# A change to a kernel

A Trainium2 kernel in Tile for eight cores. Each change is traced through the code before it is run; then its result is given, and at the end why.

## The inputs

From the reference program:

~~~python
kernel_name = 'mk_adj_resnorm_d1_adj_r2_e8f7cf'
~~~

The reference program's inputs, by name, type and shape, before any split over the cores:

~~~text
x: bfloat16 [32, 256, 384]
adj: bfloat16 [32, 256, 256]
L0_gnn_wq: bfloat16 [384, 384]
L0_gnn_bq: bfloat16 [384]
L0_gnn_wk: bfloat16 [384, 384]
L0_gnn_bk: bfloat16 [384]
L0_gnn_wv: bfloat16 [384, 384]
L0_gnn_bv: bfloat16 [384]
L0_gnn_wo: bfloat16 [384, 384]
L0_gnn_bo: bfloat16 [384]
L0_gnn_w1: bfloat16 [384, 1536]
L0_gnn_b1: bfloat16 [1536]
L0_gnn_w2: bfloat16 [1536, 384]
L0_gnn_b2: bfloat16 [384]
L0_gnn_alpha1: bfloat16 [384]
L0_gnn_gamma1: bfloat16 [384]
L0_gnn_alpha2: bfloat16 [384]
L0_gnn_gamma2: bfloat16 [384]
~~~

## The kernel

This version passes the check below.

~~~python
import concourse.bass as bass
from concourse import mybir
from concourse.libnrt import PhysicalAddress, get_fabric, logical_to_physical_core_id
BF = mybir.dt.bfloat16
F32 = mybir.dt.float32
ACT = mybir.ActivationFunctionType
ALU = mybir.AluOpType
NB, T, D, H, DH, F = 4, 256, 384, 8, 48, 1536
TOK = NB * T
SCALE = DH ** -0.5
def input_shard_spec():
    c = ("core_a", "core_b", "hbm")
    return {"x": (c, None, None), "adj": (c, None, None)}
def kernel(tc, ins, outs):
    nc = tc.nc
    out = outs[0]
    g = {k[7:]: v for k, v in ins.items() if k.startswith("L0_gnn_")}
    x, adj = ins["x"], ins["adj"]
    xf = x[:, :, :].rearrange("b t d -> (b t) d")
    with (
        tc.sbuf_pool(name="const", bufs=1) as cp,
        tc.sbuf_pool(name="work", bufs=2) as wp,
        tc.psum_pool(name="psA", bufs=2) as psA,
        tc.psum_pool(name="psB", bufs=2) as psB,
        tc.psum_pool(name="psT", bufs=2) as psT,
    ):
        xt = cp.tile([128, 8, D], BF, name="xt")
        wqk = wp.tile([128, 2, 3, D], BF, name="wqk", tag="pT")
        wq, wk = wqk[:, 0], wqk[:, 1]
        wv = cp.tile([128, 3, D], BF, name="wv")
        wo = cp.tile([128, 3, D], BF, name="wo")
        w1 = cp.tile([128, 3, F], BF, name="w1")
        w2 = cp.tile([128, 12, D], BF, name="w2")
        ad = wp.tile([128, NB, 2, T], BF, name="ad", tag="pT")
        R = cp.tile([32, 128], BF, name="R")
        ident = cp.tile([128, 128], BF, name="ident")
        ones = cp.tile([128, 128], BF, name="ones")
        wqp = cp.tile([128, 3, H, 64], BF, name="wqp")
        wkp = cp.tile([128, 3, H, 64], BF, name="wkp")
        va = cp.tile([128, 8, H, 50], BF, name="va")
        mhalf = cp.tile([128, 2], F32, name="mhalf")
        kw = {k: g[k][:, :].rearrange("(c p) f -> p c f", p=128) for k in ("wq", "wk", "wv", "wo", "w1", "w2")}
        xk = xf.rearrange("(n p) d -> p n d", p=128)
        nc.gpsimd.memset(ones[:], 1.0)
        nc.vector.memset(R[:], 0.0)
        nc.scalar.dma_start(out=wq, in_=kw["wq"])
        nc.sync.dma_start(out=xt[:, 0:4], in_=xk[:, 0:4])
        nc.scalar.dma_start(out=wk, in_=kw["wk"])
        nc.gpsimd.affine_select(out=ident[:], in_=ones[:], compare_op=ALU.is_equal, fill=0.0,
                                base=0, pattern=[[-1, 128]], channel_multiplier=1)
        for i, v_ in enumerate(("bq", "bk")):
            nc.gpsimd.dma_start(out=R[4 * i:4 * i + 4, :].rearrange("q (j e) -> q j e", j=2)[:, :, 0:DH],
                                in_=g[v_][:].rearrange("(q j d) -> q j d", q=4, j=2))
        for (v_, a, n) in (("bv", 8, 3), ("gamma1", 11, 3), ("b1", 14, 12)):
            nc.gpsimd.dma_start(out=R[a:a + n, :], in_=g[v_][:].rearrange("(n p) -> n p", p=128))
        nc.sync.dma_start(out=wv[:], in_=kw["wv"])
        nc.sync.dma_start(out=ad[:], in_=adj[:, :, :].rearrange("b (n p) k -> p b n k", p=128))
        nc.sync.dma_start(out=xt[:, 4:8], in_=xk[:, 4:8])
        nc.sync.dma_start(out=wo[:], in_=kw["wo"])
        rows = {}
        def load_row(v_):
            t_ = cp.tile([128, D], BF, name="r_" + v_)
            nc.sync.dma_start(out=t_[:], in_=g[v_][:].unsqueeze(0).broadcast_to([128, D]))
            rows[v_] = t_
        for v_ in ("bo", "alpha1", "gamma1", "b2"):
            load_row(v_)
        nc.sync.dma_start(out=w1[:], in_=kw["w1"])
        for v_ in ("alpha2", "gamma2"):
            load_row(v_)
        nc.sync.dma_start(out=w2[:], in_=kw["w2"])
        nc.vector.memset(wqp[:, :, :, DH:64], 0.0)
        nc.vector.memset(wkp[:, :, :, DH:64], 0.0)
        nc.vector.memset(va[:, :, :, DH:DH + 1], 1.0)
        nc.vector.memset(mhalf[:], -0.5)
        nc.vector.tensor_copy(wqp[:, :, :, 0:DH], wq.rearrange("p c (h e) -> p c h e", h=H))
        nc.vector.tensor_copy(wkp[:, :, :, 0:DH], wk.rearrange("p c (h e) -> p c h e", h=H))
        ptr = psT.tile([128, 32], BF, name="tp")
        nc.tensor.transpose(ptr[:], R[:], ident[0:32, 0:32])
        cols = cp.tile([128, 32], F32, name="cols")
        nc.vector.tensor_copy(cols[:], ptr[:])
        colb = cp.tile([128, 32], BF, name="colb")
        nc.vector.tensor_copy(colb[:], ptr[:])
        bqs = cp.tile([128, 4], F32, name="bqs")
        nc.vector.tensor_scalar(bqs[:], cols[:, 0:4], SCALE, None, ALU.mult)
        bvb = cp.tile([128, 3, 128], BF, name="bvb")
        nc.vector.tensor_copy(bvb[:], colb[:, 8:11].unsqueeze(2).broadcast_to([128, 3, 128]))
        qT = wp.tile([128, 4, TOK], BF, name="qT", tag="hT")
        kT = wp.tile([128, 4, TOK], BF, name="kT", tag="hT")
        ea = [cp.tile([128, 2, T], BF, name=f"ea{b}") for b in range(NB)]
        sums = cp.tile([128, 8, H], F32, name="sums")
        xT = [cp.tile([128, 3, 512], BF, name=f"xT{i}") for i in range(2)]
        x1T = [cp.tile([128, 3, 512], BF, name=f"x1T{i}") for i in range(2)]
        x1b = [cp.tile([128, D], BF, name=f"x1b{i}") for i in range(8)]
        xb = [cp.tile([128, D], BF, name=f"xb{i}") for i in range(8)]
        xg = [cp.tile([128, D], BF, name=f"xg{i}") for i in range(8)]
        every = cp.tile([128, 64, D], BF, name="every")
        mine = cp.tile([128, 8, D], BF, name="mine")
        rbo = cp.tile([128, D], BF, name="rbo")
        g1b = cp.tile([128, D], BF, name="g1b")
        def rstd(ssq, n, scale, eps):
            v_ = wp.tile([128, n], F32, name="rv")
            nc.gpsimd.tensor_scalar(v_[:], ssq, scale, eps, ALU.mult, ALU.add)
            r_ = wp.tile([128, n], F32, name="rr")
            nc.gpsimd.tensor_tensor(r_[:], v_[:], mhalf[:, 0:n], ALU.pow)
            return r_
        def x_transpose(n):
            pt = psT.tile([128, 3, 128], BF, name="tp")
            for c in range(3):
                nc.tensor.transpose(pt[:, c, :], xt[:, n, c * 128:(c + 1) * 128], ident[:])
            dst = xT[n // 4][:, :, (n % 4) * 128:(n % 4 + 1) * 128]
            if n % 2:
                nc.scalar.copy(dst, pt[:])
            else:
                nc.vector.tensor_copy(dst, pt[:])
        def adj_transpose(b):
            pa = psT.tile([128, 2, 2, 128], BF, name="tp")
            for kt in range(2):
                for qt in range(2):
                    nc.tensor.transpose(pa[:, kt, qt, :], ad[:, b, qt, kt * 128:(kt + 1) * 128], ident[:])
            nc.scalar.activation(ea[b][:], pa[:].rearrange("p k n t -> p k (n t)"), ACT.Exp)
        def qk(hf, pr):
            ts = slice(hf * 512, (hf + 1) * 512)
            ps = psA.tile([128, 2, 512], F32, name="s")
            for i, w_ in enumerate((wqp, wkp)):
                for c in range(3):
                    nc.tensor.matmul(ps[:, i, :], w_[:, c, 2 * pr:2 * pr + 2, :].rearrange("p h e -> p (h e)"),
                                     xT[hf][:, c, :], start=(c == 0), stop=(c == 2))
            nc.scalar.activation(qT[:, pr, ts], ps[:, 0, :], ACT.Identity, bias=bqs[:, pr:pr + 1], scale=SCALE)
            nc.vector.tensor_scalar(kT[:, pr, ts], ps[:, 1, :], cols[:, 4 + pr:5 + pr], None, ALU.add)
        def vproj(n):
            ps = psB.tile([128, D], F32, name="mm")
            for c in range(3):
                nc.tensor.matmul(ps[:], xT[n // 4][:, c, (n % 4) * 128:(n % 4 + 1) * 128], wv[:, c, :],
                                 start=(c == 0), stop=(c == 2))
            nc.vector.tensor_copy(va[:, n, :, 0:DH], ps[:].rearrange("p (h e) -> p h e", h=H))
        pTs = {}
        def scores(b, pr):
            if pr == 0:
                pTs[b] = wp.tile([128, H, 2, T], BF, name="pT", tag="pT")
            ps = psA.tile([128, 2, 512], F32, name="s")
            for kt in range(2):
                for j in range(2):
                    nc.tensor.matmul(ps[:, j, kt * 256:(kt + 1) * 256],
                                     kT[64 * j:64 * j + 64, pr, b * T + kt * 128: b * T + kt * 128 + 128],
                                     qT[64 * j:64 * j + 64, pr, b * T:(b + 1) * T], start=True, stop=True)
            e_ = wp.tile([128, 2, 512], BF, name="e_")
            nc.scalar.activation(e_[:], ps[:], ACT.Exp)
            nc.vector.tensor_tensor(pTs[b][:, 2 * pr:2 * pr + 2].rearrange("p j k t -> p j (k t)"), e_[:],
                                    ea[b][:].rearrange("p k t -> p (k t)").unsqueeze(1).broadcast_to([128, 2, 512]),
                                    ALU.mult)
        ctxs, xns = {}, {}
        def pv(n):
            b, qt = n // 2, n % 2
            pc = psB.tile([128, H, 49], F32, name="mm")
            for h in range(H):
                for kt in range(2):
                    nc.tensor.matmul(pc[:, h, :], pTs[b][:, h, kt, qt * 128:(qt + 1) * 128],
                                     va[:, 2 * b + kt, h, 0:49], start=(kt == 0), stop=(kt == 1))
            nc.vector.tensor_copy(sums[:, n, :], pc[:, :, 48])
            rs = wp.tile([128, H], F32, name="rs")
            nc.vector.reciprocal(rs[:], sums[:, n, :])
            ctxs[n] = wp.tile([128, H, DH], BF, name="ctx")
            nc.vector.tensor_tensor(ctxs[n][:], pc[:, :, 0:DH], rs[:].unsqueeze(2).broadcast_to([128, H, DH]), ALU.mult)
        def ctx_transpose(n):
            pt = psT.tile([128, 3, 128], BF, name="tp")
            c2 = ctxs[n][:].rearrange("p h e -> p (h e)")
            for c in range(3):
                nc.tensor.transpose(pt[:, c, :], c2[:, c * 128:(c + 1) * 128], ident[:])
            ctxs[n] = wp.tile([128, 3, 128], BF, name="ctxT")
            nc.scalar.copy(ctxs[n][:], pt[:])
        def wo_norm(n):
            po = psB.tile([128, D], F32, name="mm")
            for c in range(3):
                nc.tensor.matmul(po[:], ctxs[n][:, c, :], wo[:, c, :], start=(c == 0), stop=(c == 2))
            y = wp.tile([128, D], F32, name="y")
            nc.vector.tensor_tensor(y[:], po[:], xb[n][:], ALU.add)
            sq = wp.tile([128, D], BF, name="sq")
            ssq = wp.tile([128, 1], F32, name="ssq")
            nc.scalar.activation(sq[:], y[:], ACT.Square, accum_out=ssq[:])
            r_ = rstd(ssq[:], 1, 1.0 / D, 1e-6)
            xns[n] = wp.tile([128, D], BF, name="xn")
            nc.vector.scalar_tensor_tensor(xns[n][:], y[:], r_[:], rows["alpha1"][:], ALU.mult, ALU.mult)
            nc.gpsimd.tensor_tensor(x1b[n][:], xns[n][:], g1b[:], ALU.add)
        def x1_transpose(n):
            pt = psT.tile([128, 3, 128], BF, name="tp")
            for c in range(3):
                nc.tensor.transpose(pt[:, c, :], xns[n][:, c * 128:(c + 1) * 128], ident[:])
            nc.vector.tensor_tensor(x1T[n // 4][:, :, (n % 4) * 128:(n % 4 + 1) * 128], pt[:],
                                    cols[:, 11:14].unsqueeze(2).broadcast_to([128, 3, 128]), ALU.add)
        hTs = {}
        def ff1(hf, m2):
            if m2 == 0:
                hTs[hf] = wp.tile([128, 12, 512], BF, name="hT", tag="hT")
            ps = psA.tile([128, 2, 512], F32, name="s")
            for j in range(2):
                m = 2 * m2 + j
                for c in range(3):
                    nc.tensor.matmul(ps[:, j, :], w1[:, c, m * 128:(m + 1) * 128], x1T[hf][:, c, :],
                                     start=(c == 0), stop=(c == 2))
                nc.scalar.activation(hTs[hf][:, m, :], ps[:, j, :], ACT.Silu, bias=cols[:, 14 + m:15 + m])
        def residual_g(n):
            nc.gpsimd.tensor_tensor(xg[n][:], xt[:, n], rows["gamma2"][:], ALU.add)
        def ff2(n):
            hf, i = n // 4, n % 4
            pz = psB.tile([128, D], F32, name="mm")
            for m in range(12):
                nc.tensor.matmul(pz[:], hTs[hf][:, m, i * 128:(i + 1) * 128], w2[:, m, :], start=(m == 0), stop=(m == 11))
            y2 = wp.tile([128, D], F32, name="y2")
            nc.vector.tensor_tensor(y2[:], pz[:], x1b[n][:], ALU.add)
            sq = wp.tile([128, D], BF, name="sq")
            ssq = wp.tile([128, 1], F32, name="ssq")
            nc.scalar.activation(sq[:], y2[:], ACT.Square, accum_out=ssq[:])
            r_ = rstd(ssq[:], 1, 1.0 / D, 1e-6)
            v1 = wp.tile([128, D], F32, name="v1")
            nc.vector.tensor_tensor(v1[:], y2[:], rows["alpha2"][:], ALU.mult)
            v = wp.tile([128, D], F32, name="v")
            nc.vector.scalar_tensor_tensor(v[:], v1[:], r_[:], xg[n][:], ALU.mult, ALU.add)
            st = wp.tile([128, 6], F32, name="st")
            nc.vector.bn_stats(st[:], v[:])
            mv = wp.tile([128, 2], F32, name="mv")
            nc.vector.bn_aggr(mv[:], st[:])
            r2 = rstd(mv[:, 1:2], 1, 1.0, 1e-5)
            nc.vector.tensor_scalar(mine[:, n, :], v[:], mv[:, 0:1], r2[:], ALU.subtract, ALU.mult)
        def row_const():
            pr_ = psB.tile([128, D], F32, name="mm")
            for c in range(3):
                nc.tensor.matmul(pr_[:], bvb[:, c, :], wo[:, c, :], start=(c == 0), stop=(c == 2))
            nc.vector.tensor_tensor(rbo[:], pr_[:], rows["bo"][:], ALU.add)
            nc.gpsimd.tensor_tensor(g1b[:], rows["gamma1"][:], rows["b2"][:], ALU.add)
        def residual_b(n):
            nc.gpsimd.tensor_tensor(xb[n][:], xt[:, n], rbo[:], ALU.add)
        steps = """
        XT0 XT1 XT2 XT3 QK00 AT0 QK01 S00 QK02 S01 AT1 QK03 S02 VP0 S03 VP1 S10 VP2 S11 VP3 S12 AT2 AT3 S13
        RC RB0 RB1 XT4 XT5 PV0 XT6 PV1 XT7 QK10 CT0 CT1 RB2 RB3 QK11 WO0 S20 WO1 QK12 PV2 S21 PV3 XN0 QK13 XN1
        RB4 RB5 S22 CT2 CT3 VP4 S23 WO2 VP5 WO3 S30 VP6 VP7 S31 RB6 RB7 XN2 S32 XN3 PV4 S33 PV5
        FA00 CT4 CT5 FA01 WO4 WO5 PV6 FA02 PV7 RG0 RG1 XN4 FA03 XN5 CT6 CT7 FA04 WO6 FA05 WO7 RG2 RG3 FB0 XN6 FB1
        XN7 RG4 RG5 FB2 FB3 RG6 RG7 FA10 FA11 FA12 FA13 FA14 FA15 FB4 FB5 FB6 FB7
        """.split()
        call = dict(XT=x_transpose, AT=adj_transpose, QK=qk, S=scores, VP=vproj, PV=pv, CT=ctx_transpose, WO=wo_norm,
                    XN=x1_transpose, FA=ff1, FB=ff2, RC=row_const, RB=residual_b, RG=residual_g)
        for st_ in steps:
            k = st_.rstrip("0123456789")
            call[k](*(int(c) for c in st_[len(k):]))
        pieces = ((0, 4), (4, 6), (6, 7), (7, 8))
        ov = out[:, :, :].rearrange("(r b) (t p) d -> r p (b t) d", b=NB, p=128)
        fabric = get_fabric()
        with tc.collective(replica_groups=[list(range(8))], shared_outs=[every[:]], sems=len(pieces)) as cc:
            for gi, (lo, hi) in enumerate(pieces):
                slot = lambda r: every[:, lo * 8 + r * (hi - lo): lo * 8 + (r + 1) * (hi - lo), :]
                for arm in tc.SwitchCoreId([mybir.EngineType.Pool, mybir.EngineType.SP]):
                    rank = arm.logical % 8
                    first = arm.logical - rank
                    def address(r):
                        return PhysicalAddress.from_phys(logical_to_physical_core_id(first + r, arm.node_id_4),
                                                         node_id=arm.node_id_4)
                    def mask(r):
                        me, to = address(r), address(0)
                        return fabric.reachable_engines(me.rid, int(me.se_id), to.rid, int(to.se_id))
                    if rank:
                        to = address(0)
                        cc.remote_dma(slot(rank), mine[:, lo:hi, :], remote_sem=cc.sems[gi], pid=to.pnc,
                                      routing_id=to.rid, dma_engine_mask=mask(rank))
                    else:
                        nc.sync.dma_start(out=ov[0, :, lo:hi], in_=mine[:, lo:hi, :])
                        cc.wait_entry_barrier(synchronizes=[every[:]])
                        cc.wait_inc(cc.sems[gi], sum(bin(mask(r)).count("1") for r in range(1, 8)), acquire=[every[:]])
                        for r in range(1, 8):
                            nc.sync.dma_start(out=ov[r, :, lo:hi], in_=slot(r))
~~~

## The check

Each version is built for the chip and then run in the instruction-level simulator with its race detector on. The run must end, and the outputs must be finite and agree with the reference within bounds. A version can fail by a data race, a semaphore race, a deadlock, NaN or inf, wrong values, a read of memory that it has not written, or a refusal by the build. The simulator fills memory that was never written with NaN and refuses most reads of bytes that still belong to an earlier tile. Tile gives a tile its slot at its first write; tiles of one tag take their slots in the order in which the code first writes them, while other ready work may be reordered; a deadlock over slots is found when the kernel is built. The race detector takes semaphore waits and drains, with what follows from them, as order. Queue order serves between TensorE's matmuls and transposes, except in the row-tile case below; on another engine it does not order a compute instruction's write after an earlier compute instruction's read, whatever the distance. It also counts as data races, when nothing orders them, two engines on one PSUM bank and 32-partition quadrant, reads included; two matmuls from different row tiles of one tiling mode into one bank and quadrant; and two Pool instructions in which different Q7 cores both read or both write the same 16 partitions, the cores being counted from each operand's start partition. A wait on an engine's compute instruction covers its earlier compute instructions. Most reads of SBUF or PSUM bytes last written under another tensor's name are refused, padding included.

## Change 1, to the kernel above

~~~diff
--- before.py
+++ after.py
@@ -32,7 +32,10 @@
         w1 = cp.tile([128, 3, F], BF, name="w1")
         w2 = cp.tile([128, 12, D], BF, name="w2")
         ad = wp.tile([128, NB, 2, T], BF, name="ad", tag="pT")
-        R = cp.tile([32, 128], BF, name="R")
+        R = cp.tile([8, 128], BF, name="R")
+        R2 = cp.tile([18, 128], BF, name="R2")
+        warm = cp.tile([128, 512], BF, name="warm")
+        eps = cp.tile([128, 2], F32, name="eps")
         ident = cp.tile([128, 128], BF, name="ident")
         ones = cp.tile([128, 128], BF, name="ones")
         wqp = cp.tile([128, 3, H, 64], BF, name="wqp")
@@ -41,21 +44,23 @@
         mhalf = cp.tile([128, 2], F32, name="mhalf")
         kw = {k: g[k][:, :].rearrange("(c p) f -> p c f", p=128) for k in ("wq", "wk", "wv", "wo", "w1", "w2")}
         xk = xf.rearrange("(n p) d -> p n d", p=128)
+        nc.vector.memset(warm[:], 0.0)
+        nc.vector.memset(R[:], 0.0)
         nc.gpsimd.memset(ones[:], 1.0)
-        nc.vector.memset(R[:], 0.0)
+        nc.sync.dma_start(out=xt[:, 0:4], in_=xk[:, 0:4])
         nc.scalar.dma_start(out=wq, in_=kw["wq"])
-        nc.sync.dma_start(out=xt[:, 0:4], in_=xk[:, 0:4])
-        nc.scalar.dma_start(out=wk, in_=kw["wk"])
+        nc.sync.dma_start(out=wk, in_=kw["wk"])
         nc.gpsimd.affine_select(out=ident[:], in_=ones[:], compare_op=ALU.is_equal, fill=0.0,
                                 base=0, pattern=[[-1, 128]], channel_multiplier=1)
         for i, v_ in enumerate(("bq", "bk")):
-            nc.gpsimd.dma_start(out=R[4 * i:4 * i + 4, :].rearrange("q (j e) -> q j e", j=2)[:, :, 0:DH],
+            nc.scalar.dma_start(out=R[4 * i:4 * i + 4, :].rearrange("q (j e) -> q j e", j=2)[:, :, 0:DH],
                                 in_=g[v_][:].rearrange("(q j d) -> q j d", q=4, j=2))
         for (v_, a, n) in (("bv", 8, 3), ("gamma1", 11, 3), ("b1", 14, 12)):
-            nc.gpsimd.dma_start(out=R[a:a + n, :], in_=g[v_][:].rearrange("(n p) -> n p", p=128))
+            nc.gpsimd.dma_start(out=R2[a - 8:a - 8 + n, :], in_=g[v_][:].rearrange("(n p) -> n p", p=128))
         nc.sync.dma_start(out=wv[:], in_=kw["wv"])
-        nc.sync.dma_start(out=ad[:], in_=adj[:, :, :].rearrange("b (n p) k -> p b n k", p=128))
+        nc.sync.dma_start(out=ad[:, 0:2], in_=adj[0:2, :, :].rearrange("b (n p) k -> p b n k", p=128))
         nc.sync.dma_start(out=xt[:, 4:8], in_=xk[:, 4:8])
+        nc.sync.dma_start(out=ad[:, 2:4], in_=adj[2:4, :, :].rearrange("b (n p) k -> p b n k", p=128))
         nc.sync.dma_start(out=wo[:], in_=kw["wo"])
         rows = {}
         def load_row(v_):
@@ -72,18 +77,28 @@
         nc.vector.memset(wkp[:, :, :, DH:64], 0.0)
         nc.vector.memset(va[:, :, :, DH:DH + 1], 1.0)
         nc.vector.memset(mhalf[:], -0.5)
+        nc.vector.memset(eps[:, 0:1], 1e-6)
+        nc.vector.memset(eps[:, 1:2], 1e-5)
         nc.vector.tensor_copy(wqp[:, :, :, 0:DH], wq.rearrange("p c (h e) -> p c h e", h=H))
         nc.vector.tensor_copy(wkp[:, :, :, 0:DH], wk.rearrange("p c (h e) -> p c h e", h=H))
-        ptr = psT.tile([128, 32], BF, name="tp")
-        nc.tensor.transpose(ptr[:], R[:], ident[0:32, 0:32])
-        cols = cp.tile([128, 32], F32, name="cols")
-        nc.vector.tensor_copy(cols[:], ptr[:])
-        colb = cp.tile([128, 32], BF, name="colb")
-        nc.vector.tensor_copy(colb[:], ptr[:])
+        cols = cp.tile([128, 8], F32, name="cols")
+        cols2 = cp.tile([128, 18], F32, name="cols2")
         bqs = cp.tile([128, 4], F32, name="bqs")
-        nc.vector.tensor_scalar(bqs[:], cols[:, 0:4], SCALE, None, ALU.mult)
         bvb = cp.tile([128, 3, 128], BF, name="bvb")
-        nc.vector.tensor_copy(bvb[:], colb[:, 8:11].unsqueeze(2).broadcast_to([128, 3, 128]))
+        def warm_up(k):
+            pw = psA.tile([128, 2, 512], F32, name="s")
+            for i in range(k):
+                nc.tensor.matmul(pw[:, i % 2, :], warm[:, 0:128], warm[:], start=True, stop=True)
+        def columns1():
+            ptr = psT.tile([128, 8], BF, name="tp")
+            nc.tensor.transpose(ptr[:], R[:], ident[0:8, 0:8])
+            nc.vector.tensor_copy(cols[:], ptr[:])
+            nc.vector.tensor_scalar(bqs[:], cols[:, 0:4], SCALE, None, ALU.mult)
+        def columns2():
+            ptr = psT.tile([128, 18], BF, name="tp")
+            nc.tensor.transpose(ptr[:], R2[:], ident[0:18, 0:18])
+            nc.vector.tensor_copy(cols2[:], ptr[:])
+            nc.vector.tensor_copy(bvb[:], ptr[:, 0:3].unsqueeze(2).broadcast_to([128, 3, 128]))
         qT = wp.tile([128, 4, TOK], BF, name="qT", tag="hT")
         kT = wp.tile([128, 4, TOK], BF, name="kT", tag="hT")
         ea = [cp.tile([128, 2, T], BF, name=f"ea{b}") for b in range(NB)]
@@ -93,7 +108,7 @@
         x1b = [cp.tile([128, D], BF, name=f"x1b{i}") for i in range(8)]
         xb = [cp.tile([128, D], BF, name=f"xb{i}") for i in range(8)]
         xg = [cp.tile([128, D], BF, name=f"xg{i}") for i in range(8)]
-        every = cp.tile([128, 64, D], BF, name="every")
+        every = cp.tile([128, 56, D], BF, name="every")
         mine = cp.tile([128, 8, D], BF, name="mine")
         rbo = cp.tile([128, D], BF, name="rbo")
         g1b = cp.tile([128, D], BF, name="g1b")
@@ -102,6 +117,12 @@
             nc.gpsimd.tensor_scalar(v_[:], ssq, scale, eps, ALU.mult, ALU.add)
             r_ = wp.tile([128, n], F32, name="rr")
             nc.gpsimd.tensor_tensor(r_[:], v_[:], mhalf[:, 0:n], ALU.pow)
+            return r_
+        def rstd_act(ssq, scale, which):
+            v_ = wp.tile([128, 1], F32, name="rv")
+            nc.scalar.activation(v_[:], ssq, ACT.Sqrt, bias=eps[:, which:which + 1], scale=scale)
+            r_ = wp.tile([128, 1], F32, name="rr")
+            nc.vector.reciprocal(r_[:], v_[:])
             return r_
         def x_transpose(n):
             pt = psT.tile([128, 3, 128], BF, name="tp")
@@ -186,7 +207,7 @@
             for c in range(3):
                 nc.tensor.transpose(pt[:, c, :], xns[n][:, c * 128:(c + 1) * 128], ident[:])
             nc.vector.tensor_tensor(x1T[n // 4][:, :, (n % 4) * 128:(n % 4 + 1) * 128], pt[:],
-                                    cols[:, 11:14].unsqueeze(2).broadcast_to([128, 3, 128]), ALU.add)
+                                    cols2[:, 3:6].unsqueeze(2).broadcast_to([128, 3, 128]), ALU.add)
         hTs = {}
         def ff1(hf, m2):
             if m2 == 0:
@@ -197,7 +218,7 @@
                 for c in range(3):
                     nc.tensor.matmul(ps[:, j, :], w1[:, c, m * 128:(m + 1) * 128], x1T[hf][:, c, :],
                                      start=(c == 0), stop=(c == 2))
-                nc.scalar.activation(hTs[hf][:, m, :], ps[:, j, :], ACT.Silu, bias=cols[:, 14 + m:15 + m])
+                nc.scalar.activation(hTs[hf][:, m, :], ps[:, j, :], ACT.Silu, bias=cols2[:, 6 + m:7 + m])
         def residual_g(n):
             nc.gpsimd.tensor_tensor(xg[n][:], xt[:, n], rows["gamma2"][:], ALU.add)
         def ff2(n):
@@ -210,7 +231,7 @@
             sq = wp.tile([128, D], BF, name="sq")
             ssq = wp.tile([128, 1], F32, name="ssq")
             nc.scalar.activation(sq[:], y2[:], ACT.Square, accum_out=ssq[:])
-            r_ = rstd(ssq[:], 1, 1.0 / D, 1e-6)
+            r_ = rstd_act(ssq[:], 1.0 / D, 0) if hf else rstd(ssq[:], 1, 1.0 / D, 1e-6)
             v1 = wp.tile([128, D], F32, name="v1")
             nc.vector.tensor_tensor(v1[:], y2[:], rows["alpha2"][:], ALU.mult)
             v = wp.tile([128, D], F32, name="v")
@@ -219,7 +240,7 @@
             nc.vector.bn_stats(st[:], v[:])
             mv = wp.tile([128, 2], F32, name="mv")
             nc.vector.bn_aggr(mv[:], st[:])
-            r2 = rstd(mv[:, 1:2], 1, 1.0, 1e-5)
+            r2 = rstd_act(mv[:, 1:2], 1.0, 1) if hf else rstd(mv[:, 1:2], 1, 1.0, 1e-5)
             nc.vector.tensor_scalar(mine[:, n, :], v[:], mv[:, 0:1], r2[:], ALU.subtract, ALU.mult)
         def row_const():
             pr_ = psB.tile([128, D], F32, name="mm")
@@ -230,39 +251,52 @@
         def residual_b(n):
             nc.gpsimd.tensor_tensor(xb[n][:], xt[:, n], rbo[:], ALU.add)
         steps = """
-        XT0 XT1 XT2 XT3 QK00 AT0 QK01 S00 QK02 S01 AT1 QK03 S02 VP0 S03 VP1 S10 VP2 S11 VP3 S12 AT2 AT3 S13
+        WU12 XT0 XT1 XT2 XT3 QK00 CA CB AT0 QK01 S00 QK02 S01 AT1 QK03 S02 VP0 S03 VP1 S10 VP2 S11 VP3 S12 AT2 AT3 S13
         RC RB0 RB1 XT4 XT5 PV0 XT6 PV1 XT7 QK10 CT0 CT1 RB2 RB3 QK11 WO0 S20 WO1 QK12 PV2 S21 PV3 XN0 QK13 XN1
         RB4 RB5 S22 CT2 CT3 VP4 S23 WO2 VP5 WO3 S30 VP6 VP7 S31 RB6 RB7 XN2 S32 XN3 PV4 S33 PV5
         FA00 CT4 CT5 FA01 WO4 WO5 PV6 FA02 PV7 RG0 RG1 XN4 FA03 XN5 CT6 CT7 FA04 WO6 FA05 WO7 RG2 RG3 FB0 XN6 FB1
         XN7 RG4 RG5 FB2 FB3 RG6 RG7 FA10 FA11 FA12 FA13 FA14 FA15 FB4 FB5 FB6 FB7
         """.split()
-        call = dict(XT=x_transpose, AT=adj_transpose, QK=qk, S=scores, VP=vproj, PV=pv, CT=ctx_transpose, WO=wo_norm,
+        call = dict(WU=warm_up, CA=columns1, CB=columns2, XT=x_transpose, AT=adj_transpose, QK=qk, S=scores, VP=vproj, PV=pv, CT=ctx_transpose, WO=wo_norm,
                     XN=x1_transpose, FA=ff1, FB=ff2, RC=row_const, RB=residual_b, RG=residual_g)
-        for st_ in steps:
-            k = st_.rstrip("0123456789")
-            call[k](*(int(c) for c in st_[len(k):]))
-        pieces = ((0, 4), (4, 6), (6, 7), (7, 8))
+        def run(names):
+            for st_ in names:
+                k = st_.rstrip("0123456789")
+                arg = st_[len(k):]
+                call[k](*([int(arg)] if k == "WU" else (int(c) for c in arg)))
         ov = out[:, :, :].rearrange("(r b) (t p) d -> r p (b t) d", b=NB, p=128)
         fabric = get_fabric()
-        with tc.collective(replica_groups=[list(range(8))], shared_outs=[every[:]], sems=len(pieces)) as cc:
-            for gi, (lo, hi) in enumerate(pieces):
-                slot = lambda r: every[:, lo * 8 + r * (hi - lo): lo * 8 + (r + 1) * (hi - lo), :]
-                for arm in tc.SwitchCoreId([mybir.EngineType.Pool, mybir.EngineType.SP]):
-                    rank = arm.logical % 8
-                    first = arm.logical - rank
-                    def address(r):
-                        return PhysicalAddress.from_phys(logical_to_physical_core_id(first + r, arm.node_id_4),
-                                                         node_id=arm.node_id_4)
-                    def mask(r):
-                        me, to = address(r), address(0)
-                        return fabric.reachable_engines(me.rid, int(me.se_id), to.rid, int(to.se_id))
+        pieces = ((0, 4), (4, 6), (6, 7), (7, 8))
+        def exchange(cc, which):
+            for arm in tc.SwitchCoreId([mybir.EngineType.Pool, mybir.EngineType.SP]):
+                rank = arm.logical % 8
+                first = arm.logical - rank
+                def address(r):
+                    return PhysicalAddress.from_phys(logical_to_physical_core_id(first + r, arm.node_id_4),
+                                                     node_id=arm.node_id_4)
+                def mask(r):
+                    me, to = address(r), address(0)
+                    return fabric.reachable_engines(me.rid, int(me.se_id), to.rid, int(to.se_id))
+                for gi in which:
+                    lo, hi = pieces[gi]
+                    w = hi - lo
                     if rank:
                         to = address(0)
-                        cc.remote_dma(slot(rank), mine[:, lo:hi, :], remote_sem=cc.sems[gi], pid=to.pnc,
-                                      routing_id=to.rid, dma_engine_mask=mask(rank))
+                        cc.remote_dma(every[:, lo * 7 + (rank - 1) * w: lo * 7 + rank * w, :], mine[:, lo:hi, :],
+                                      remote_sem=cc.sems[gi], pid=to.pnc, routing_id=to.rid, dma_engine_mask=mask(rank))
                     else:
                         nc.sync.dma_start(out=ov[0, :, lo:hi], in_=mine[:, lo:hi, :])
-                        cc.wait_entry_barrier(synchronizes=[every[:]])
+                        if gi == 0:
+                            cc.wait_entry_barrier(synchronizes=[every[:]])
                         cc.wait_inc(cc.sems[gi], sum(bin(mask(r)).count("1") for r in range(1, 8)), acquire=[every[:]])
-                        for r in range(1, 8):
-                            nc.sync.dma_start(out=ov[r, :, lo:hi], in_=slot(r))
+                        got = every[:, lo * 7:hi * 7].rearrange("p (r t) d -> p r t d", t=w)
+                        for t in range(w):
+                            nc.sync.dma_start(out=ov[1:8, :, lo + t].rearrange("r p d -> p r d"), in_=got[:, :, t])
+        cut = steps.index("FA12")
+        with tc.collective(replica_groups=[list(range(8))], shared_outs=[every[:]], sems=len(pieces)) as cc:
+            with tc.manual_schedule(engines={mybir.EngineType.PE}):
+                run(steps[:cut])
+            exchange(cc, [0])
+            with tc.manual_schedule(engines={mybir.EngineType.PE}):
+                run(steps[cut:])
+            exchange(cc, [1, 2, 3])
~~~

### Trace

1. Hunks in order.
- Tiles: `R` shrinks to [8,128]; `R2` [18,128], `warm` [128,512] and `eps` [128,2] F32 are new.
- Loads: `xt[:, 0:4]` comes first, `wk` moves to sync, the bias rows of `R` go to the scalar queue, `R2` is filled by gpsimd, and `ad` is split into two halves.
- Column setup: the inline transpose into `cols`, `colb`, `bqs`, `bvb` becomes the functions `columns1` and `columns2`; `warm_up` is new (psA tag `s`, psT tag `tp`).
- `every` goes from 64 to 56 rows per partition.
- `rstd_act` (ScalarE Sqrt, VectorE reciprocal) serves `ff2` when `hf` is 1.
- `x1_transpose` and `ff1` read `cols2` in place of `cols`.
- Steps: `WU12` in front, `CA CB` after `QK00`; a `run` function and `exchange(cc, which)`; PE under `manual_schedule`, cut at `FA12`.

2. `R` and `R2` fills. `R` is memset over 8 rows, then rows 0:4 and 4:8 get `[:, :, 0:DH]`, so columns 48..63 of each 64 keep zero. `R2` has no memset. Its DMAs write rows 0:3 (`bv`, a=8), 3:6 (`gamma1`, a=11) and 6:18 (`b1`, a=14). That is all 18 rows at 128 columns each, so nothing in it stays unwritten.

3. Column indices. In `cols2`, `bv` is 0:3, `gamma1` 3:6 and `b1` 6:18. `x1_transpose` reads 3:6. `ff1` reads 6+m for m=0..11, the last being 17:18. `cols` is read at 4+pr, the last 7:8, within 8 columns. The indices agree with the rows.

4. `columns1` and `columns2` operands. Transposes of [8,128] and [18,128] bf16 give [128,8] and [128,18] bf16 in PSUM. The Trainium skill says that a PE transpose of 2-byte elements writes pairs as one 4-byte word; 8 and 18 are even and unit step, so each element lands in its place. VectorE reads of bf16 in PSUM are allowed by the same skill.

5. Are the results of those functions written before they are read? Formerly the writes `nc.vector.tensor_copy(cols[:], ptr[:])` and `nc.vector.tensor_scalar(bqs[:], cols[:, 0:4], SCALE, None, ALU.mult)` ran inline, ahead of the step loop. Now they run only when the step `CA` is called. The list begins `WU12 XT0 XT1 XT2 XT3 QK00 CA CB AT0 QK01`.

6. The loop by hand. `run(steps[:cut])` takes the names in order. Trip 1: `WU12`, k="WU", arg "12", `warm_up(12)`. Trips 2 to 5: `x_transpose(0..3)`. Trip 6: `QK00`, k="QK", `qk(0, 0)`. Its six matmuls go into `ps`, then it issues `nc.scalar.activation(qT[:, pr, ts], ps[:, 0, :], ACT.Identity, bias=bqs[:, pr:pr + 1], scale=SCALE)`, reading `bqs[:, 0:1]`. Next comes `nc.vector.tensor_scalar(kT[:, pr, ts], ps[:, 1, :], cols[:, 4 + pr:5 + pr], None, ALU.add)`, reading `cols[:, 4:5]`. Trip 7 is `CA`, the first and only writer of `cols` and `bqs`.

7. Could Tile put the write first all the same? Dependencies are recorded per instruction as the code issues it. At trip 6 there is no earlier write to `bqs` or `cols`, so no read-after-write edge arises. When `CA` comes, its writes are recorded as following those reads. The scheduler would thus keep the read before the write. `manual_schedule` names only PE and does not alter the ScalarE and VectorE dependencies. No memset or DMA of `cols` or `bqs` exists elsewhere. The read meets memory that this kernel has not written under that name; both tiles would not even have a slot, since a slot comes at the first write. Found: an unwritten read, on every schedule.

8. Does a later step share it? `cols2` is first read by `XN0` and `bvb` by `RC`, both after `CB`. `QK01` comes after `CA`. Only `QK00` is hit.

9. `warm_up`. Twelve matmuls alternate between the two banks of one `s` slot, all with `start=True`, never read. `warm` is memset fully. All are TensorE writes with K=128, so queue order serves, and the slot frees afterwards.

10. Fixed PE order and the `pT` tag. Slots: `wqk`, `ad`, then `pTs[0]` in the slot of `wqk`. `pTs[1]` (S10) needs `ad` free, and the last reader is `AT3`. PE order is S10 VP2 S11 VP3 S12 AT2 AT3. The mult of S10 waits, holding an `e_`; S11 holds the other. The matmuls of S12 need only a psA slot, freed by the Exp of S10, so PE reaches `AT3` on the two `tp` slots. `ad` then frees. The suspicion of a slot cycle closes.

11. Other slots. `hT` for `FA00` needs `qT`/`kT` freed, last read at S33, earlier in the list. `xn` has at most two live: XN0 XN1 precede WO2, XN2 XN3 precede WO4, XN4 XN5 precede WO6.

12. `rstd_act`. `eps` here is the outer tile, written by two memsets; the `eps` parameter of `rstd` shadows it only inside `rstd`. Sqrt of variance plus 1e-5, then VectorE reciprocal, matches pow -0.5.

13. Exchange. Piece 0 uses rows 0..27 (7 ranks of 4), piece 1 28..41, piece 2 42..48, piece 3 49..55; 56 in all. `got[:, :, t]` is [128,7,384], as is the rearranged output. `mine` rows 0..3 come from FB0..FB3, before the cut. Each `wait_inc` has its own semaphore. The entry barrier at `gi == 0` precedes the later pieces.

14. Space: `every` loses 8×768 = 6144 bytes per partition, while `warm` adds 1024 and `R2` 256; the total falls.

15. Weighing: the one fault is certain. `QK00` would read `bqs` and `cols` ahead of `CA`. It should be met as a read of unwritten memory. A less likely form is a build that stalls because the read wants a slot that only the later write gives; the printed lines do not show which comes first. The forecast is a refusal of that read.

Verdict before the run: it reads memory that it has not written, or goes out of bounds (chance of passing: 4 in 100).

### Result

The version read memory that it had not written, or went out of bounds.

~~~text
concourse.bass_interp.WorkerFailure: Worker process crashed during simulation: 1 (exit code 1), 2 (exit code 1), 3 (exit code 1), 4 (exit code 1), 5 (exit code 1), 6 (exit code 1), 7 (exit code 1), 8 (exit code 1)
Worker 1 raised RuntimeError: Attempt to read data for sbuf tensor bqs_167 (id: 31) accessed memory that's uninitialized
(The other workers' errors are in this exception's `raised`, and on stderr.)
~~~

## Trying a fix

Steps 6 and 7 found this fault: `bqs_167`, uninitialized in Worker 1's message, is the `bqs` that `QK00` reads ahead of `CA`. A repair can issue `CA` before `QK00`; moving that one step also cures `cols` and keeps the new functions.

~~~diff
--- before.py
+++ after.py
@@ -252,5 +252,5 @@
             nc.gpsimd.tensor_tensor(xb[n][:], xt[:, n], rbo[:], ALU.add)
         steps = """
-        WU12 XT0 XT1 XT2 XT3 QK00 CA CB AT0 QK01 S00 QK02 S01 AT1 QK03 S02 VP0 S03 VP1 S10 VP2 S11 VP3 S12 AT2 AT3 S13
+        WU12 XT0 XT1 XT2 XT3 CA QK00 CB AT0 QK01 S00 QK02 S01 AT1 QK03 S02 VP0 S03 VP1 S10 VP2 S11 VP3 S12 AT2 AT3 S13
         RC RB0 RB1 XT4 XT5 PV0 XT6 PV1 XT7 QK10 CT0 CT1 RB2 RB3 QK11 WO0 S20 WO1 QK12 PV2 S21 PV3 XN0 QK13 XN1
         RB4 RB5 S22 CT2 CT3 VP4 S23 WO2 VP5 WO3 S30 VP6 VP7 S31 RB6 RB7 XN2 S32 XN3 PV4 S33 PV5
~~~

`CA` now writes `cols` and `bqs` before `qk(0, 0)` records its reads, and `CB` still precedes `RC` and `XN0`. Its `tp` tile follows that of `XT3`, whose predecessors are freed by plain copies, so no slot cycle arises. No space is added. The remaining risk is a fault that the early stop hid, chiefly in the two exchanges inside one collective or the two fixed TensorE schedules. A pass is more likely than not. Chance of passing: 80 in 100.

The patched version passed the check.

The run confirms that writing `cols` and `bqs` ahead of `QK00` removes the fault and that nothing behind it fails the check; the patched version was not run on a chip. It gives up one overlap: the transpose of `R` now precedes `QK00`'s matmuls in the fixed TensorE order, so they follow the bias loads. Calling `columns1` once, in `qk(0, 0)` between those matmuls and the Identity activation, in place of the step `CA`, should keep it.

## Why change 1 failed

The deciding rule, that bytes must be written before they are read, comes from the check and the message. Dependencies follow the order in which the code issues instructions. Before change 1 the writes stood inline, ahead of the step loop, and protected both reads. A chip would be harmed too: by the code's order the bias would be whatever the bytes held, corrupting `qT` for pair 0 of the first half, and `kT` through `cols` (not run).

The trace in hindsight. The forecast before the first run was right, and steps 5 to 7 decided it. Step 7's "both tiles would not even have a slot" holds only until `CA`'s write gives them one: the build ended with `bqs` placed, and the simulator met the read. Step 15's "a build that stalls because the read wants a slot" was a guess, and the result rules it out.

Step 1's "psT tag `tp`" does not belong to `warm_up`, which takes only the psA tile; `columns1` and `columns2` take the `tp` tiles. Nothing rests on the slip.

Step 11 is incomplete for `xn`: "XN0 XN1 precede WO2, XN2 XN3 precede WO4, XN4 XN5 precede WO6" is true of the list, but slot reuse also waits on the Pool reads that form `x1b`, which it leaves out. The patched version keeps the exchange and the later step order, and its pass bears out the conclusions of steps 10, 11 and 13.

To carry over. When inline setup becomes a function called from a step list, find the first step that reads each tile the function writes, evacuations and bias operands included, and check that the call stands before it.
